# A change to a kernel

A Trainium2 kernel in Tile for eight cores. Each change is traced through the code before it is run; then its result is given, and at the end why.

## The inputs

From the reference program:

~~~python
kernel_name = 'mk_adaln_d1_jaxref_r8_79fd5a'
_drawn_inputs = setup_float32
def setup_float32(seed: int=0):
    np.random.seed(seed)
    _w = jnp.asarray
    def _L0_attn_setup():
        import jax, jax.numpy as jnp
        import numpy as np
        B, S, E = (2, 256, 128)
        H, W_SIZE = (16, 128)
        D = E // H
        key = jax.random.key(0)
        ks = jax.random.split(key, 7)
        std = 1.0 / np.sqrt(E)
        return {'x': jax.random.normal(ks[0], (B, S, E), dtype=jnp.float32), 'Wq': jax.random.normal(ks[1], (E, E), dtype=jnp.float32) * std, 'bq': jax.random.normal(ks[2], (E,), dtype=jnp.float32) * std, 'Wk': jax.random.normal(ks[3], (E, E), dtype=jnp.float32) * std, 'bk': jax.random.normal(ks[4], (E,), dtype=jnp.float32) * std, 'Wv': jax.random.normal(ks[5], (E, E), dtype=jnp.float32) * std, 'bv': jax.random.normal(ks[6], (E,), dtype=jnp.float32) * std}
    _L0_attn_in = _L0_attn_setup()
    def _L0_ffn_setup():
        import jax, jax.numpy as jnp
        import numpy as np
        D_MODEL = 128
        N_EXPERTS = 8
        TOP_K = 2
        FFN_HIDDEN = 4 * D_MODEL
        key = jax.random.key(0)
        ks = jax.random.split(key, 6)
        def xavier(k, shape):
            fan_in, fan_out = (shape[-2], shape[-1])
            lim = jnp.sqrt(6.0 / (fan_in + fan_out))
            return jax.random.uniform(k, shape, jnp.float32, -lim, lim)
        x = jax.random.normal(ks[0], (4, 256, D_MODEL), jnp.float32)
        w_gate = xavier(ks[1], (N_EXPERTS, D_MODEL))
        W1 = xavier(ks[2], (N_EXPERTS, D_MODEL, FFN_HIDDEN))
        b1 = jnp.zeros((N_EXPERTS, FFN_HIDDEN), jnp.float32)
        W2 = xavier(ks[3], (N_EXPERTS, FFN_HIDDEN, D_MODEL))
        b2 = jnp.zeros((N_EXPERTS, D_MODEL), jnp.float32)
        return {'x': x, 'w_gate': w_gate, 'W1': W1, 'b1': b1, 'W2': W2, 'b2': b2}
    _L0_ffn_in = _L0_ffn_setup()
    _L0_c = _w((lambda *s: np.random.randn(*s).astype(np.float32) * 0.05)(32, 128))
    _L0_wmod = _w((lambda *s: np.random.randn(*s).astype(np.float32) * 0.05)(128, 6 * 128) * 128 ** (-0.5))
    _d = {'L0_attn_x': _L0_attn_in['x'], 'L0_attn_Wq': _L0_attn_in['Wq'], 'L0_attn_bq': _L0_attn_in['bq'], 'L0_attn_Wk': _L0_attn_in['Wk'], 'L0_attn_bk': _L0_attn_in['bk'], 'L0_attn_Wv': _L0_attn_in['Wv'], 'L0_attn_bv': _L0_attn_in['bv'], 'L0_ffn_w_gate': _L0_ffn_in['w_gate'], 'L0_ffn_W1': _L0_ffn_in['W1'], 'L0_ffn_b1': _L0_ffn_in['b1'], 'L0_ffn_W2': _L0_ffn_in['W2'], 'L0_ffn_b2': _L0_ffn_in['b2'], 'L0_c': _L0_c, 'L0_wmod': _L0_wmod}
    _x0 = _d['L0_attn_x']
    _d['L0_attn_x'] = jax.random.normal(jax.random.fold_in(jax.random.key(0), 1), (32, 256, 128), dtype=_x0.dtype)
    del _x0
    return _d
def setup_float32(seed=0):
    import zlib
    import numpy as np
    out = dict(_drawn_inputs(seed))
    spreads = {'L0_ffn_b1': (0.0, 0.764), 'L0_ffn_b2': (0.0, 0.611)}
    factors = {'L0_attn_bq': 8.0, 'L0_attn_bk': 8.0, 'L0_attn_bv': 8.0}
    for name, (base, spread) in spreads.items():
        noise = np.random.default_rng([zlib.crc32(name.encode()), seed]).standard_normal(out[name].shape)
        drawn = base * np.exp(spread * noise) if base else spread * noise
        out[name] = jnp.asarray(drawn.astype(out[name].dtype))
    for name, factor in factors.items():
        out[name] = (out[name] * factor).astype(out[name].dtype)
    return out
def setup_inputs():
    return {k: jnp.asarray(v).astype(jnp.bfloat16) for k, v in setup_float32(0).items()}
~~~

## The kernel

This version passes the check below. Parts that the changes do not touch are left out, as marked.

~~~python
import concourse.bass as bass
from concourse import mybir
from concourse.bass import MemoryType
F32 = mybir.dt.float32
BF16 = mybir.dt.bfloat16
I32 = mybir.dt.int32
ALU = mybir.AluOpType
ACTF = mybir.ActivationFunctionType
ENG = mybir.EngineType
AXX = mybir.AxisListType.X
NB = 4
S = 256
E = 128
H = 16
D = 8
NX = 8
HC = 4
SCALE = float(D) ** -0.5
LIMIT = 128
def input_shard_spec():
    shard = ("core_a", "core_b", "hbm")
    return {"L0_attn_x": (shard, None, None), "L0_c": (shard, None)}
def kernel(tc, ins, outs):
    nc = tc.nc
    x, out = ins["L0_attn_x"], outs[0]
# ... lines 26 to 33 stand in the diff
    ):
        xn = cp.tile([128, 2, NB, E], BF16, name="xn")
        xr = cp.tile([128, NB, 2, E], BF16, name="xr")
        c_sb = cp.tile([NB, E], BF16, name="c_sb")
        wq_sb = cp.tile([128, 3, E], BF16, name="wq_sb")
        wmod_sb = cp.tile([128, 6, E], BF16, name="wmod_sb")
        w1_sb = cp.tile([128, NX, 512], BF16, name="w1_sb")
        w2_sb = cp.tile([128, NX * HC, E], BF16, name="w2_sb")
# ... lines 42 to 62 stand in the diff
        warm = cp.tile([128, 512], BF16, name="warm")
# ... lines 64 to 73 stand in the diff
        half8 = cp.tile([128, 8], F32, name="half8")
# ... lines 75 to 84 stand in the diff
        in_s = [True]
        def tps(dtype=F32, shape=(128, 512), name="t"):
            if in_s[0]:
                return ps_s.tile(list(shape), dtype, name=name, tag="s")
            return ps_t.tile(list(shape), dtype, name=name, tag="t")
        def dummy(n, ap):
            for _ in range(n):
                nc.tensor.matmul(ap, warm[:, 0:128], warm[:], start=True, stop=True)
        warm_ps = ps_o.tile([128, 512], F32, name="warm_ps", tag="o")
        dummy(5, warm_ps[:])
        pc = tps(BF16, (128, 8), name="p_c")
        nc.tensor.transpose(pc[:, 0:NB], c_sb[:], ident[0:NB, 0:NB])
        th_ = cp.tile([128, NB], F32, name="th_")
        nc.scalar.activation(th_[:], pc[:, 0:NB], ACTF.Tanh, scale=0.5)
        silu2 = cp.tile([128, NB], BF16, name="silu2")
        def stats2(srcs, tag):
            n = len(srcs)
            st = wp.tile([128, n, 6], F32, name="st", tag="st" + tag)
            mv = wp.tile([128, n, 2], F32, name="mv", tag="mv" + tag)
            rs = wp.tile([128, n], F32, name="rs", tag="rs" + tag)
            for i, s in enumerate(srcs):
                nc.vector.bn_stats(st[:, i, :], s)
            for i in range(n):
                nc.vector.bn_aggr(mv[:, i, :], st[:, i, :])
            nc.vector.tensor_scalar(rs[:], mv[:, :, 1], 1e-5, None, ALU.add)
            return mv, rs
        def rsqrt(rs):
            n = rs.shape[1]
            nc.gpsimd.tensor_tensor(rs[:], rs[:], half8[:, 0:n], ALU.pow)
        def weight_T(i):
            p = tps(BF16, (128, 128), name="p_w")
            nc.tensor.transpose(p[:], wq_sb[:, i, :], ident[:])
# ... lines 117 to 125 stand in the diff
            rsqrt(ln0[k][1])
            if k == 0:
                nc.vector.scalar_tensor_tensor(silu2[:], th_[:], 1.0, pc[:, 0:NB], ALU.add, ALU.mult)
        pm = tps(F32, (128, 6, NB), name="pm")
        for n in range(6):
# ... lines 131 to 146 stand in the diff
        hT = cp.tile([128, NB, S], BF16, name="hT")
        def ln1_z(th, k, mv, rs):
            z = wp.tile([128, 2, E], BF16, name="z1", tag="z1%d" % k)
            for i in range(2):
                nc.vector.tensor_scalar(z[:, i, :], xn[:, th, 2 * k + i, :], mv[:, i, 0:1], rs[:, i : i + 1], ALU.subtract, ALU.mult)
            return z
        def ln1_T(z):
            p = tps(BF16, (128, 2, 128), name="p_z")
            for i in range(2):
                nc.tensor.transpose(p[:, i, :], z[:, i, :], ident[:])
            return p
        def ln1_evac(th, k, p, act):
            for i in range(2):
                b = 2 * k + i
                dst = hT[:, b, th * 128 : th * 128 + 128]
                if act:
                    nc.scalar.activation(dst, p[:, i, :], ACTF.Identity, scale=mod[:, 1, b : b + 1], bias=mod[:, 0, b : b + 1])
                else:
                    nc.vector.tensor_scalar(dst, p[:, i, :], mod[:, 1, b : b + 1], mod[:, 0, b : b + 1], ALU.mult, ALU.add)
# ... lines 166 to 215 stand in the diff
        gates = cp.tile([128, 2, NB, E], F32, name="gates")
# ... lines 217 to 274 stand in the diff
            nc.vector.tensor_tensor(x1[:, bs, :, cols], x1[:, bs, :, cols], xr[:, bs, :, cols], ALU.add)
        def guard(dst):
            rv = recs[:].rearrange("p g x -> p (g x)")
            g1 = wp.tile([128, 128], F32, name="g1_")
            nc.vector.tensor_scalar(g1[:], rv, 1e-30, None, ALU.is_ge)
            g2 = wp.tile([128, 128], F32, name="g2_")
# ... lines 281 to 318 stand in the diff
            mv, rs = stats2([x1[:, c, r, :] for c, r in tiles], "b")
            yield
            rsqrt(rs)
            yield
            z = wp.tile([128, 4, E], BF16, name="z2", tag="z2")
            for i, (c, r) in enumerate(tiles):
                nc.vector.tensor_scalar(z[:, i, :], x1[:, c, r, :], mv[:, i, 0:1], rs[:, i : i + 1], ALU.subtract, ALU.mult)
            yield
            p = tps(BF16, (128, 4, 128), name="p_z2")
            for i in range(4):
                nc.tensor.transpose(p[:, i, :], z[:, i, :], ident[:])
            for i, c in enumerate(cs):
                nc.vector.tensor_scalar(h2T[:, c, :], p[:, 2 * i : 2 * i + 2].rearrange("p a b -> p (a b)"), mod[:, 4, c : c + 1], mod[:, 3, c : c + 1], ALU.mult, ALU.add)
            yield
            pl = tps(F32, (128, 4, NX), name="p_l")
            for i, (c, r) in enumerate(tiles):
                nc.tensor.matmul(pl[:, i, :], h2T[:, c, r * 128 : (r + 1) * 128], wgT[:], start=True, stop=True)
            lg = wp.tile([128, 4, NX], F32, name="lg")
            nc.vector.tensor_copy(lg[:], pl[:])
            m8 = wp.tile([128, 4, 8], F32, name="m8")
# ... lines 339 to 341 left out
            df = wp.tile(sh4, F32, name="df")
            nc.vector.tensor_tensor(df[:], lg[:], m8[:, :, 0:1].to_broadcast(sh4), ALU.subtract)
            sel = wp.tile(sh4, F32, name="sel")
            nc.vector.tensor_tensor(sel[:], lg[:], m8[:, :, 1:2].to_broadcast(sh4), ALU.is_ge)
            yield
            tt = wp.tile(sh4, F32, name="tt")
            nc.scalar.activation(tt[:], df[:], ACTF.Tanh, scale=0.5)
            yield
            den = wp.tile(sh4, F32, name="den")
            nc.vector.tensor_scalar(den[:], tt[:], -1.0, 1.0, ALU.mult, ALU.add)
            nc.vector.reciprocal(den[:], den[:])
            ex = wp.tile(sh4, F32, name="ex")
            nc.vector.scalar_tensor_tensor(ex[:], tt[:], 1.0, den[:], ALU.add, ALU.mult)
            sm = wp.tile([128, 4, 1], F32, name="sm")
            nc.vector.reduce_sum(sm[:], ex[:], axis=AXX)
            nc.vector.reciprocal(sm[:], sm[:])
            nc.vector.tensor_tensor(ex[:], ex[:], sel[:], ALU.mult)
            nc.vector.tensor_tensor(cw[:, cs[0] : cs[1] + 1].rearrange("p a r e -> p (a r) e"), ex[:], sm[:].to_broadcast(sh4), ALU.mult)
            yield
# ... lines 361 to 363 left out
        def small_T():
            p = tps(BF16, (128, 64), name="p_sm")
            nc.tensor.transpose(p[:, 0:32], b1_sb[:], ident[0:32, 0:32])
            nc.tensor.transpose(p[:, 32:40], wg_sb[:], ident[0:NX, 0:NX])
            nc.vector.tensor_copy(smal[:, 0:40], p[:, 0:40])
            nc.vector.tensor_copy(wgT[:], smal[:, 32:40])
        def gate_rows():
            g2 = mod[:, 2::3, :]
            sg = cp.tile([128, 2, NB], F32, name="g_sg")
            nc.vector.tensor_scalar(sg[:], g2, 0.0, 0.5, ALU.is_ge, ALU.subtract)
            ab = cp.tile([128, 2, NB], F32, name="g_ab")
            nc.vector.tensor_tensor(ab[:], g2, sg[:], ALU.mult)
            gc = cp.tile([128, 2, NB], F32, name="g_c")
            nc.vector.tensor_scalar(ab[:], ab[:], 4.0, 0.5, ALU.mult, ALU.max)
            nc.vector.tensor_tensor(gc[:], ab[:], sg[:], ALU.mult)
            hi = cp.tile([128, 2, NB], BF16, name="g_hi")
            nc.vector.tensor_copy(hi[:], gc[:])
            lo = cp.tile([128, 2, NB], BF16, name="g_lo")
            nc.vector.tensor_tensor(lo[:], gc[:], hi[:], ALU.subtract)
            yield
            for i in range(2):
                for hb in range(2):
                    p = tps(F32, (128, 2, 128), name="p_gt")
                    for b in range(2):
                        for k, part in enumerate((hi, lo)):
# ... lines 389 to 398 stand in the diff
            for _, rs in stats:
                rsqrt(rs)
# ... lines 401 to 442 stand in the diff
        nc.gpsimd.memset(obs[0][:, 4 * E : NC0], 1.0)
        accs, pys, gs_of, phs = {}, {}, {}, {}
        def ffn_bias(half):
            cwb = wp.tile([128, 4, NX], BF16, name="cwb")
            nc.vector.tensor_copy(cwb[:], cw[:, 2 * half : 2 * half + 2].rearrange("p a r e -> p (a r) e"))
            pcw = tps(BF16, (128, 512), name="p_cw")
            for t in range(4):
                nc.tensor.transpose(pcw[0:NX, t * 128 : (t + 1) * 128], cwb[:, t, :], ident[:])
            cwT = wp.tile([NX, 512], BF16, name="cwT")
            nc.vector.tensor_copy(cwT[:], pcw[0:NX, :])
            yield
            pb = tps(F32, (128, 4, E), name="p_b")
            for t in range(4):
                nc.tensor.matmul(pb[:, t, :], cwT[:, t * 128 : (t + 1) * 128], b2_sb[:], start=True, stop=True)
            nc.vector.tensor_tensor(accs[half][:], accs[half][:], pb[:], ALU.add)
            yield
        def g1(half, e, hp):
            rhs = h2T[:, 2 * half : 2 * half + 2, :].rearrange("p a b -> p (a b)")
            ph = ps_s.tile([128, 2, 512], F32, name="p_h", tag="s")
            phs[(half, e, hp)] = ph
            for k in range(2):
                hc = hp * 2 + k
                nc.tensor.matmul(ph[:, k, :], w1_sb[:, e, hc * 128 : (hc + 1) * 128], rhs, start=True, stop=True)
        def gelu(half, e, hp):
            ph = phs.pop((half, e, hp))
            for k in range(2):
                hc = hp * 2 + k
                g = gp.tile([128, 512], BF16, name="g")
                nc.scalar.activation(g[:], ph[:, k, :], ACTF.Gelu, bias=b1T[:, e * HC + hc : e * HC + hc + 1])
                gs_of.setdefault((half, e), []).append(g)
        def g2(half, e, part):
            pool, tag = ((ps_o, "o"), (ps_t, "t"))[part]
            py, gs = pool.tile([128, 2, E], F32, name="p_y", tag=tag), gs_of[(half, e)]
            if e == 0 and part == 0:
                accs[half] = wp.tile([128, 4, E], F32, name="acc")
            acc = accs[half]
            for t in (2 * part, 2 * part + 1):
                for hc in range(HC):
                    nc.tensor.matmul(py[:, t % 2, :], gs[hc][:, t * 128 : (t + 1) * 128], w2_sb[:, e * HC + hc, :], start=(hc == 0), stop=(hc == HC - 1))
            for t in (2 * part, 2 * part + 1):
                wcol = cw[:, 2 * half + t // 2, t % 2, e : e + 1]
                if e == 0:
                    nc.vector.tensor_scalar(acc[:, t, :], py[:, t % 2, :], wcol, None, ALU.mult)
                else:
                    nc.vector.scalar_tensor_tensor(acc[:, t, :], py[:, t % 2, :], wcol, acc[:, t, :], ALU.mult, ALU.add)
        def finish_half(half):
            acc = accs[half]
            for bi in range(2):
                av = acc[:, 2 * bi : 2 * bi + 2, :]
                nc.vector.tensor_tensor(av, av, gates[:, 1, half * 2 + bi, :][:, None, :].to_broadcast([128, 2, E]), ALU.mult)
                nc.vector.tensor_tensor(obs[half][:, bi * 256 : bi * 256 + 256].rearrange("p (r e) -> p r e", r=2), av, x1[:, half * 2 + bi], ALU.add)
        ov = out.rearrange("(k h b) (p r) e -> h p k b r e", k=8, h=2, r=2)
        def gather(half):
            ev, iv = everys[half][:], obs[half][:]
            with tc.collective(replica_groups=[list(range(8))], shared_outs=[ev], sems=1) as cc:
                (recv,) = cc.sems
                cc.remote_dma_broadcast_einops(ev, iv, remote_sem=recv, repeat="R p f -> S p R f")
                cc.wait_inc(recv, 16, acquire=[ev])
# ... lines 501 to 507 stand in the diff
        pz = ln1_T(z1)
        dummy(2, warm_alt[:])
# ... lines 510 to 562 stand in the diff
        halfsteps = [(half, e, hp) for half in range(2) for e in range(NX) for hp in range(2)]
        g1(*halfsteps[0])
        pend = []
        for k, (half, e, hp) in enumerate(halfsteps):
            gelu(half, e, hp)
            if k + 1 < len(halfsteps):
                g1(*halfsteps[k + 1])
            if k < 3:
                next(st_post[0], None)
            if k >= 2:
                ph, pe, _ = halfsteps[k - 2]
                g2(ph, pe, hp)
                if pe == NX - 1 and hp == 1:
                    finish_half(ph)
                    gather(ph)
            if 3 <= k:
                next(b0, None)
            if 3 <= k:
                next(post1, None)
            if 20 <= k:
                next(b1, None)
            if k == 30:
                ok8 = wp.tile([128, 1], BF16, name="ok8")
                nc.vector.tensor_reduce(ok8[:], everys[0][:, :, 4 * E], AXX, ALU.min)
                pg = tps(F32, (128, 8), name="p_g")
                nc.tensor.matmul(pg[0:1, 0:1], ok8[:], ones1[:], start=True, stop=True)
                fl = wp.tile([1, 1], I32, name="fl")
# ... lines 590 to 596 left out
        with tc.If(good < LIMIT):
            safe_attention()
            for pr in range(2):
                residual(slice(2 * pr, 2 * pr + 2), slice(0, E))
                for _ in post(pr):
                    pass
            for half in range(2):
                for e in range(NX):
                    gs_of.pop((half, e), None)
# ... lines 606 to 610 left out
                for _ in ffn_bias(half):
# ... lines 612 to 614 left out
~~~

## The check

Each version is built for the chip and then run in the instruction-level simulator with its race detector on. The run must end, and the outputs must be finite and agree with the reference within bounds. A version can fail by a data race, a semaphore race, a deadlock, NaN or inf, wrong values, a read of memory that it has not written, or a refusal by the build. The simulator fills memory that was never written with NaN and refuses most reads of bytes that still belong to an earlier tile. Tile gives a tile its slot at its first write; tiles of one tag take their slots in the order in which the code first writes them, while other ready work may be reordered; a deadlock over slots is found when the kernel is built. The race detector takes semaphore waits and drains, with what follows from them, as order. Queue order serves between TensorE's matmuls and transposes, except in the row-tile case below; on another engine it does not order a compute instruction's write after an earlier compute instruction's read, whatever the distance. It also counts as data races, when nothing orders them, two engines on one PSUM bank and 32-partition quadrant, reads included; two matmuls from different row tiles of one tiling mode into one bank and quadrant; and two Pool instructions in which different Q7 cores both read or both write the same 16 partitions, the cores being counted from each operand's start partition. A wait on an engine's compute instruction covers its earlier compute instructions. Most reads of SBUF or PSUM bytes last written under another tensor's name are refused, padding included.

## Change 1, to the kernel above

~~~diff
--- before.py
+++ after.py
@@ -26,8 +26,9 @@
     with (
         tc.sbuf_pool(name="const", bufs=1) as cp,
         tc.sbuf_pool(name="work", bufs=2) as wp,
-        tc.sbuf_pool(name="probs", bufs=7) as pp,
+        tc.sbuf_pool(name="probs", bufs=12) as pp,
         tc.sbuf_pool(name="gel", bufs=10) as gp,
+        tc.tile_pool(name="dr", bufs=1, space=MemoryType.DRAM) as dp,
         tc.psum_pool(name="ps_s", bufs=3) as ps_s,
         tc.psum_pool(name="ps_o", bufs=1) as ps_o,
         tc.psum_pool(name="ps_t", bufs=1) as ps_t,
@@ -42,21 +43,21 @@
         b1_sb = cp.tile([NX * HC, 128], BF16, name="b1_sb")
         b2_sb = cp.tile([NX, E], BF16, name="b2_sb")
         wg_sb = cp.tile([NX, E], BF16, name="wg_sb")
-        b16 = cp.tile([16, 3, D], BF16, name="b16")
+        bq16 = cp.tile([16, D], BF16, name="bq16")
+        bk4 = cp.tile([4, 32], BF16, name="bk4")
+        bv1 = cp.tile([1, E], BF16, name="bv1")
         xv = x.rearrange("b (i p) e -> i p b e", p=128)
         nc.sync.dma_start(out=xn[:, 0], in_=xv[0])
         nc.scalar.dma_start(out=c_sb[:], in_=ins["L0_c"][:, :])
         nc.scalar.dma_start(out=wmod_sb[:], in_=ins["L0_wmod"].rearrange("k (n e) -> k n e", n=6))
-        for i, n in ((1, "k"), (0, "q"), (2, "v")):
-            nc.sync.dma_start(out=b16[:, i, :], in_=ins["L0_attn_b" + n].rearrange("(g d) -> g d", d=D))
+        for i, n, t in ((1, "k", bk4), (0, "q", bq16), (2, "v", bv1)):
+            nc.sync.dma_start(out=t[:], in_=ins["L0_attn_b" + n].rearrange("(g d) -> g d", d=t.shape[1]))
             nc.sync.dma_start(out=wq_sb[:, i, :], in_=ins["L0_attn_W" + n][:, :])
         nc.sync.dma_start(out=xn[:, 1], in_=xv[1])
         nc.sync.dma_start(out=xr[:], in_=x.rearrange("b (p r) e -> p b r e", r=2))
         nc.sync.dma_start(out=wg_sb[:], in_=ins["L0_ffn_w_gate"][:, :])
         nc.sync.dma_start(out=b1_sb[:], in_=ins["L0_ffn_b1"].rearrange("e (h p) -> (e h) p", p=128))
         nc.sync.dma_start(out=b2_sb[:], in_=ins["L0_ffn_b2"][:, :])
-        nc.sync.dma_start(out=w1_sb[:], in_=ins["L0_ffn_W1"].rearrange("e d h -> d e h"))
-        nc.sync.dma_start(out=w2_sb[:], in_=ins["L0_ffn_W2"].rearrange("e (h p) d -> p (e h) d", p=128))
         ident = cp.tile([128, 128], BF16, name="ident")
         nc.gpsimd.memset(ident[:], 0.0)
         nc.gpsimd.affine_select(out=ident[:], in_=ident[:], pattern=[[-1, 128]], compare_op=ALU.not_equal, fill=1.0, base=0, channel_multiplier=1)
@@ -64,10 +65,8 @@
         nc.vector.memset(warm[:], 0.0)
         scr = cp.tile([128, 1], F32, name="scr")
         nc.scalar.activation(scr[:], warm[:, 0:1], ACTF.Exp)
-        wpad = cp.tile([128, 3, 16, 32], BF16, name="wpad")
-        nc.vector.memset(wpad[:], 0.0)
-        bpad = cp.tile([16, 3, 4, 32], BF16, name="bpad")
-        nc.vector.memset(bpad[:], 0.0)
+        wqr = cp.tile([128, 16, 4, D], BF16, name="wqr")
+        wkv = cp.tile([128, 2, E], BF16, name="wkv")
         e16 = cp.tile([16, 16, 64], BF16, name="e16")
         nc.vector.memset(e16[:], 0.0)
         nc.gpsimd.affine_select(out=e16[:], in_=e16[:], pattern=[[-1, 16], [0, 64]], compare_op=ALU.not_equal, fill=1.0, base=0, channel_multiplier=1)
@@ -75,10 +74,16 @@
         nc.vector.memset(half8[:], -0.5)
         ones1 = cp.tile([128, 1], BF16, name="ones1")
         nc.vector.memset(ones1[:], 1.0)
-        vT = cp.tile([128, S, H], BF16, name="vT")
         qT = cp.tile([128, S, H], BF16, name="qT")
         kT = cp.tile([128, S, H], BF16, name="kT")
-        v_sb = cp.tile([128, NB, H, 2, 9], BF16, name="v_sb")
+        v_sb = [cp.tile([128, NB, 8, 2, 32], BF16, name="v_sb%d" % i) for i in range(2)]
+        for t in v_sb:
+            nc.vector.memset(t[:], 0.0)
+            nc.vector.memset(t[:, :, :, :, 8:9], 1.0)
+        ones_r = cp.tile([1, 128], BF16, name="ones_r")
+        nc.vector.memset(ones_r[:], 1.0)
+        mask4 = cp.tile([128, 4], F32, name="mask4")
+        nc.vector.tensor_reduce(mask4[:], ident[:].rearrange("p (c g d) -> p g c d", c=4, d=D), mybir.AxisListType.XY, ALU.add)
         m01 = cp.tile([128, 2, S], F32, name="m01")
         ms = tc.manual_schedule(engines={ENG.PE, ENG.Activation, ENG.DVE, ENG.Pool})
         ms.__enter__()
@@ -117,9 +122,9 @@
             return p
         dummy(3, warm_ps[:])
         pk = weight_T(1)
-        nc.scalar.copy(wpad[:, 1, :, 0:D], pk[:].rearrange("p (g d) -> p g d", d=D))
+        nc.scalar.copy(wkv[:, 0], pk[:])
         pq = weight_T(0)
-        nc.scalar.copy(wpad[:, 0, :, 0:D], pq[:].rearrange("p (g d) -> p g d", d=D))
+        nc.scalar.copy(wqr[:], pq[:].rearrange("p (g d) -> p g d", d=D)[:, :, None, :].to_broadcast([128, 16, 4, D]))
         ln0 = []
         for k in range(2):
             ln0.append(stats2([xn[:, 0, b, :] for b in (2 * k, 2 * k + 1)], "a%d" % k))
@@ -131,16 +136,20 @@
             nc.tensor.matmul(pm[:, n, :], wmod_sb[:, n, :], silu2[:], start=True, stop=True)
         dummy(2, warm_ps[:])
         mod = cp.tile([128, 6, NB], F32, name="mod")
-        bsp = cp.tile([128, 3, 16], F32, name="bsp")
-        def bias_pad(i):
-            nc.vector.tensor_copy(bpad[:, i, :, 0:D], b16[:, i, :][:, None, :].to_broadcast([16, 4, D]))
+        bsp = cp.tile([128, 16], F32, name="bsp")
+        bkd = cp.tile([128, 4], F32, name="bkd")
+        bqp = cp.tile([16, 16, D], BF16, name="bqp")
+        bkp = cp.tile([4, 4, 32], BF16, name="bkp")
+        def bias_pad():
+            nc.vector.tensor_copy(bqp[:], bq16[:][:, None, :].to_broadcast([16, 16, D]))
+            nc.vector.tensor_copy(bkp[:], bk4[:][:, None, :].to_broadcast([4, 4, 32]))
         def bias_setup():
-            pbs = tps(F32, (128, 3, 16), name="p_bs")
-            for i in (0, 1, 2):
-                nc.tensor.matmul(pbs[:, i, :], bpad[:, i].rearrange("g c d -> g (c d)"), ident[0:16, 0:16], start=True, stop=True)
-            nc.vector.tensor_copy(bsp[:], pbs[:])
+            pbs = tps(F32, (128, 32), name="p_bs")
+            nc.tensor.matmul(pbs[:, 0:4], bkp[:].rearrange("g c d -> g (c d)"), ident[0:4, 0:4], start=True, stop=True)
+            nc.tensor.matmul(pbs[:, 16:32], bqp[:].rearrange("g c d -> g (c d)"), ident[0:16, 0:16], start=True, stop=True)
+            nc.vector.tensor_copy(bkd[:], pbs[:, 0:4])
+            nc.vector.tensor_copy(bsp[:], pbs[:, 16:32])
         def late_consts():
-            nc.gpsimd.memset(v_sb[:, :, :, :, 8:9], 1.0)
             nc.gpsimd.memset(m01[:], 1.0)
             nc.gpsimd.affine_select(out=m01[:], in_=m01[:], pattern=[[-1, 2], [1, S]], compare_op=ALU.is_ge, fill=0.0, base=128, channel_multiplier=-2)
             nc.gpsimd.affine_select(out=m01[:], in_=m01[:], pattern=[[1, 2], [-1, S]], compare_op=ALU.is_gt, fill=0.0, base=128, channel_multiplier=2)
@@ -166,50 +175,57 @@
         z0 = ln1_z(0, 0, *ln0[0])
         nc.vector.tensor_scalar(mod[:], pm[:], 0.5, None, ALU.mult)
         nc.vector.tensor_scalar(mod[:, 1::3, :], mod[:, 1::3, :], 1.0, None, ALU.add)
-        bias_pad(1)
+        bias_pad()
         z1 = ln1_z(0, 1, *ln0[1])
-        bias_pad(0)
-        bias_pad(2)
         in_s[0] = False
         warm_alt = ps_s.tile([128, 512], F32, name="warm_alt", tag="s")
-        pk0 = [ps_t.tile([128, 8, 64], F32, name="p_k0", tag="t"), ps_o.tile([128, 8, 64], F32, name="p_k1", tag="o")]
+        pq0 = [ps_t.tile([128, 8, 64], F32, name="p_q0", tag="t"), ps_o.tile([128, 8, 64], F32, name="p_q1", tag="o")]
         in_s[0] = True
-        QKV = (qT, kT, vT)
-        def spread_mm(p, i, tq, gh, first):
+        def rows(ch, q):
+            if ch < 2:
+                return hT[:, q, ch * 64 : ch * 64 + 64]
+            return hT[:, 2 * (ch - 2) + q % 2, 128 + (q // 2) * 64 : 192 + (q // 2) * 64]
+        def bias_mm(p, gh):
+            for c in range(4):
+                nc.tensor.matmul(p[32 * c : 32 * c + 32].rearrange("p g t -> p (g t)"), bqp[:, 0:4].rearrange("g c d -> g (c d)"), e16[:, gh * 8 : gh * 8 + 8, :].rearrange("p g t -> p (g t)"), start=True, stop=False)
+        def q_mm(p, ch, gh, first):
             for gi in range(8):
-                for c in range(NB):
-                    nc.tensor.matmul(p[32 * c : 32 * c + 32, gi, :], wpad[:, i, gh * 8 + gi, :], hT[:, c, tq * 64 : tq * 64 + 64], start=first, stop=first or gi == 7)
-        def bias_mm(p, i, gh):
-            for c in range(NB):
-                nc.tensor.matmul(p[32 * c : 32 * c + 32].rearrange("p g t -> p (g t)"), bpad[:, i, c, :], e16[:, gh * 8 : gh * 8 + 8, :].rearrange("p g t -> p (g t)"), start=True, stop=False)
-        def spread_out(p, i, tq, gh, eng):
-            dst = QKV[i][:, tq * 64 : tq * 64 + 64, gh * 8 : gh * 8 + 8].rearrange("p t g -> p g t")
-            if eng == "a":
+                for q in range(4):
+                    nc.tensor.matmul(p[32 * q : 32 * q + 32, gi, :], wqr[:, gh * 8 + gi].rearrange("p a d -> p (a d)"), rows(ch, q), start=first, stop=first or gi == 7)
+        def q_out(p, ch, gh, act):
+            dst = qT[:, ch * 64 : ch * 64 + 64, gh * 8 : gh * 8 + 8].rearrange("p t g -> p g t")
+            if act:
                 nc.scalar.copy(dst, p)
             else:
-                nc.vector.tensor_tensor(dst, p, bsp[:, i, gh * 8 : gh * 8 + 8][:, :, None].to_broadcast([128, 8, 64]), ALU.add)
-        def spread(i, tq, gh, eng="v"):
-            p = tps(F32, (128, 8, 64), name="p_sp")
-            if eng == "a":
-                bias_mm(p, i, gh)
-            spread_mm(p, i, tq, gh, eng != "a")
-            spread_out(p[:], i, tq, gh, eng)
-        def v_heads(tq):
-            pv = tps(F32, (128, 256), name="p_v")
-            for k in range(8):
-                h, jb = tq * 4 + k // 2, k % 2
-                nc.tensor.matmul(
-                    pv[:, k * 32 : (k + 1) * 32],
-                    vT[:, h * 16 + jb * 8 : h * 16 + jb * 8 + 8, :].rearrange("p t g -> p (t g)"),
-                    ident[:].rearrange("p (c x) -> p c x", c=4)[:, :, 0:8],
-                    start=True, stop=True,
-                )
-            nc.vector.tensor_copy(
-                v_sb[:, :, tq * 4 : tq * 4 + 4, :, 0:8].rearrange("p c h j d -> p c (h j) d"),
-                pv[:].rearrange("p (k c d) -> p c k d", c=4, d=8),
-            )
+                nc.vector.tensor_tensor(dst, p, bsp[:, gh * 8 : gh * 8 + 8][:, :, None].to_broadcast([128, 8, 64]), ALU.add)
+        def q_chunk(ch, gh):
+            p = tps(F32, (128, 8, 64), name="p_q")
+            q_mm(p, ch, gh, True)
+            q_out(p[:], ch, gh, False)
+        def k_chunk(ch):
+            p = tps(F32, (128, 4, 64), name="p_k")
+            for G in range(4):
+                for q in range(4):
+                    nc.tensor.matmul(p[32 * q : 32 * q + 32, G, :], wkv[:, 0, G * 32 : G * 32 + 32], rows(ch, q), start=True, stop=True)
+            for G in range(4):
+                nc.vector.scalar_tensor_tensor(
+                    kT[:, ch * 64 : ch * 64 + 64, G * 4 : G * 4 + 4], p[:, G, :, None].to_broadcast([128, 64, 4]), bkd[:, G : G + 1],
+                    mask4[:][:, None, :].to_broadcast([128, 64, 4]), ALU.add, ALU.mult)
+        v_dr = [dp.tile([NB, 128, E], BF16, name="v_dr%d" % i) for i in range(2)]
+        v_nat = [cp.tile([128, NB, E], BF16, name="v_nat%d" % i) for i in range(2)]
+        def v_proj(th, act):
+            p = tps(F32, (128, NB, E), name="p_v")
+            nc.tensor.matmul(p[:], ones_r[:], bv1[:][:, None, :].to_broadcast([1, NB, E]), start=True, stop=False)
+            for c in range(NB):
+                nc.tensor.matmul(p[:, c, :], hT[:, c, th * 128 : th * 128 + 128], wkv[:, 1], start=False, stop=c == NB - 1)
+            if act:
+                nc.scalar.copy(v_nat[th][:], p[:])
+            else:
+                nc.vector.tensor_copy(v_nat[th][:], p[:])
+            nc.sync.dma_start(out=v_dr[th][:].rearrange("c t e -> t c e"), in_=v_nat[th][:])
+            nc.sync.dma_start(out=v_sb[th][:].rearrange("p c k j x -> p (c k j) x")[:, :, 0:D], in_=v_dr[th][:].rearrange("c (k t) (g d) -> (t g) (c k) d", t=8, d=D))
         at = cp.tile([128, NB, 2, E], F32, name="at")
-        recs = cp.tile([128, 4, 32], F32, name="recs")
+        recs = cp.tile([128, 8, 16], F32, name="recs")
         x1 = cp.tile([128, NB, 2, E], F32, name="x1")
         h2T = cp.tile([128, NB, S], BF16, name="h2T")
         cw = cp.tile([128, NB, 2, NX], F32, name="cw")
@@ -217,58 +233,70 @@
         qv = qT[:].rearrange("p t g -> p (t g)")
         kv = kT[:].rearrange("p t g -> p (t g)")
         one_reg = nc.gpsimd.to_reg(1.0)
-        units = [(pr, 0, h) for h in range(8) for pr in range(2)] + [(pr, 1, h) for pr in range(2) for h in range(8, 16)]
-        st_ps, st_P, st_o, st_post = {}, {}, {}, []
-        def emit_qk(us, warmer=0):
-            for u in us:
+        NS = 16
+        st_ps, st_P, st_post = {}, {}, []
+        def emit_qk(s):
+            for u in (2 * s, 2 * s + 1):
                 st_ps[u] = ps_s.tile([128, 2, 2, S], F32, name="s_ps", tag="s")
-            if warmer:
-                nc.tensor.matmul(st_ps[us[0]][:].rearrange("p a b c -> p (a b c)")[:, 0:warmer], warm[:, 0:128], warm[:, 0:warmer], start=True, stop=True)
             for jb in range(2):
-                for u in us:
-                    pr, th, h = units[u]
-                    for ci in range(2):
-                        c = pr * 2 + ci
-                        nc.tensor.matmul(
-                            st_ps[u][:, ci, jb, :],
-                            kv[32 * c : 32 * c + 32, h * 256 + jb * 128 : h * 256 + jb * 128 + 128],
-                            qv[32 * c : 32 * c + 32, h * 256 : h * 256 + 256],
-                            start=True, stop=True,
-                        )
+                for q in range(4):
+                    nc.tensor.matmul(
+                        st_ps[2 * s + q // 2][:, q % 2, jb, :],
+                        kv[32 * q : 32 * q + 32, s * 256 + jb * 128 : s * 256 + jb * 128 + 128],
+                        qv[32 * q : 32 * q + 32, s * 256 : s * 256 + 256],
+                        start=True, stop=True,
+                    )
         def emit_exp(u):
             P = pp.tile([128, 2, 2, S], BF16, name="P")
             st_P[u] = P
             nc.scalar.activation(P[:], st_ps.pop(u)[:], ACTF.Exp, scale=SCALE)
             nc.gpsimd.affine_select(out=P[:, :, 0, 128:256], in_=P[:, :, 0, 128:256], pattern=[[0, 2], [-1, 128]], compare_op=ALU.is_ge, fill=one_reg, base=0, channel_multiplier=1)
             nc.gpsimd.affine_select(out=P[:, :, 1, 0:128], in_=P[:, :, 1, 0:128], pattern=[[0, 2], [1, 128]], compare_op=ALU.is_gt, fill=one_reg, base=0, channel_multiplier=-1)
-        def group_of(u):
-            pr, th, h = units[u]
-            return h // 4 if th == 0 else 2 + pr
-        def emit_pv(u):
-            pr, th, h = units[u]
-            g = group_of(u)
-            if u == 0 or group_of(u - 1) != g:
-                o = ps_o.tile([128, 288], F32, name="o_ps", tag="o")
-                st_o[g] = o[:].rearrange("p (x h d) -> p x h d", x=8 if th == 0 else 4, d=9)
-            o = st_o[g]
-            hh = h % 4 if th == 0 else h % 8
-            P = st_P.pop(u)
-            Pv = P[:].rearrange("p c j (i r) -> p c j r i", r=2)
-            for ci in range(2):
-                for r in range(2):
-                    x = 4 * (pr if th == 0 else 0) + 2 * ci + r
-                    for jb in range(2):
-                        nc.tensor.matmul(o[:, x, hh, :], Pv[:, ci, jb, r, :], v_sb[:, pr * 2 + ci, h, jb, :], start=(jb == 0), stop=(jb == 1))
-            if u + 1 == len(units) or group_of(u + 1) != g:
-                n, nh = (8, 4) if th == 0 else (4, 8)
-                rec = recs[:, g].rearrange("p (x h) -> p x h", x=n)
-                nc.vector.reciprocal(rec, o[:, :, :, 8])
-                cols = slice(g * 32, g * 32 + 32) if th == 0 else slice(64, 128)
-                bs = slice(0, 4) if th == 0 else slice(2 * pr, 2 * pr + 2)
-                nc.vector.tensor_tensor(
-                    at[:, bs, :, cols].rearrange("p c r (h d) -> p (c r) h d", d=D),
-                    o[:, :, :, 0:8], rec[:, :, :, None].to_broadcast([128, n, nh, D]), ALU.mult)
-                residual(bs, cols)
+        def v_of(s, q, jb):
+            if s < 8:
+                return v_sb[0][:, q, s, jb, :]
+            pr, k = (s - 8) // 4, s % 4
+            return v_sb[1][:, 2 * pr + q % 2, 4 * (q // 2) + k, jb, :]
+        oo_of, oT_of = {}, {}
+        def emit_pv(s):
+            if s % 2 == 0:
+                oo_of[s // 2] = ps_o.tile([128, 512], F32, name="o_ps", tag="o")
+            o = oo_of[s // 2]
+            for jb in range(2):
+                for q in range(4):
+                    nc.tensor.matmul(o[32 * q : 32 * q + 32, 0:256], v_of(s, q, jb), st_P[2 * s + q // 2][:, q % 2, jb, :], start=(jb == 0), stop=(jb == 1))
+            for u in (2 * s, 2 * s + 1):
+                st_P.pop(u)
+            oT = wp.tile([128, 256], BF16, name="oT")
+            nc.vector.tensor_copy(oT[:], o[:, 0:256])
+            oT_of[s] = oT
+        sel9 = ident[:].rearrange("p (q x) -> p q x", q=4)[:, :, 0:9]
+        def emit_t(s):
+            oT, g = oT_of.pop(s), s // 2
+            o = oo_of[g][:, 256:400].rearrange("p (t q r d) -> p t q r d", t=2, q=4, r=2)
+            for r in range(2):
+                nc.tensor.matmul(o[:, s % 2, :, r, :], oT[:, r::2], sel9, start=True, stop=True)
+            if s % 2 == 0:
+                return
+            rec = recs[:, g].rearrange("p (t q r) -> p t q r", t=2, q=4)
+            nc.vector.reciprocal(rec, o[:, :, :, :, 8])
+            for t in range(2):
+                h0 = s - 1 + t
+                if s < 8:
+                    dst = at[:, :, :, h0 * D : h0 * D + D].rearrange("p c r d -> p (c r) d")
+                    src, rc, sh = o[:, t].rearrange("p q r d -> p (q r) d"), rec[:, t].rearrange("p q r -> p (q r)"), [128, 8, D]
+                    nc.vector.tensor_tensor(dst, src[:, :, 0:8], rc[:, :, None].to_broadcast(sh), ALU.mult)
+                else:
+                    pr, k = (h0 - 8) // 4, h0 % 4
+                    dst = at[:, 2 * pr : 2 * pr + 2, :, 64:128].rearrange("p c r (hh k d) -> p hh (c r) k d", hh=2, d=D)[:, :, :, k, :]
+                    src, rc = o[:, t].rearrange("p (hh c) r d -> p hh (c r) d", hh=2), rec[:, t].rearrange("p (hh c) r -> p hh (c r)", hh=2)
+                    nc.vector.tensor_tensor(dst, src[:, :, :, 0:8], rc[:, :, :, None].to_broadcast([128, 2, 4, D]), ALU.mult)
+            if s % 4 == 3:
+                if s < 8:
+                    residual(slice(0, 4), slice((s // 4) * 32, (s // 4) * 32 + 32))
+                else:
+                    pr = (s - 8) // 4
+                    residual(slice(2 * pr, 2 * pr + 2), slice(64, 128))
         def residual(bs, cols):
             n, nb = cols.stop - cols.start, bs.stop - bs.start
             nc.vector.tensor_tensor(x1[:, bs, :, cols], at[:, bs, :, cols], gates[:, 0, bs, cols][:, :, None, :].to_broadcast([128, nb, 2, n]), ALU.mult)
@@ -281,38 +309,44 @@
             nc.vector.scalar_tensor_tensor(g2[:], rv, 1e20, g1[:], ALU.is_le, ALU.mult)
             nc.vector.tensor_reduce(dst, g2[:], AXX, ALU.min)
         def safe_attention():
-            with tc.For_i(0, H, 1) as h:
-                qs = wp.tile([128, S], BF16, name="qs")
-                nc.vector.tensor_copy(qs[:], qv[:, bass.ds(h * 256, 256)])
-                ks = wp.tile([128, S], BF16, name="ks")
-                nc.vector.tensor_copy(ks[:], kv[:, bass.ds(h * 256, 256)])
-                vs = wp.tile([128, NB, 1, 2, 9], BF16, name="vs")
-                nc.vector.tensor_copy(vs[:], v_sb[:, :, bass.ds(h, 1), :, :])
-                for c in range(NB):
-                    s = tps(F32, (128, 2, S), name="f_s")
-                    for r in range(2):
-                        nc.tensor.matmul(s[:, r, :], qs[32 * c : 32 * c + D, r::2], ks[32 * c : 32 * c + D, :], start=True, stop=True)
-                    sm = wp.tile([128, 2, S], F32, name="f_sm")
-                    nc.vector.tensor_tensor(sm[:], s[:], m01[:], ALU.mult)
-                    nm = wp.tile([128, 2], F32, name="f_nm")
-                    nc.vector.reduce_max(nm[:], sm[:], axis=AXX)
-                    nc.vector.tensor_scalar(nm[:], nm[:], -SCALE, None, ALU.mult)
-                    Pf = wp.tile([128, 2, S], BF16, name="f_P")
-                    for r in range(2):
-                        nc.scalar.activation(Pf[:, r, :], sm[:, r, :], ACTF.Exp, bias=nm[:, r : r + 1], scale=SCALE)
-                    pt = tps(BF16, (128, 2, 2, 128), name="f_pt")
-                    for r in range(2):
-                        for jb in range(2):
-                            nc.tensor.transpose(pt[:, r, jb, :], Pf[:, r, jb * 128 : jb * 128 + 128], ident[:])
-                    PT = wp.tile([128, 2, 2, 128], BF16, name="f_PT")
-                    nc.vector.tensor_copy(PT[:], pt[:])
-                    po = tps(F32, (128, 2, 16), name="f_o")
-                    for r in range(2):
-                        for jb in range(2):
-                            nc.tensor.matmul(po[:, r, 0:9], PT[:, r, jb, :], vs[:, c, 0, jb, :], start=(jb == 0), stop=(jb == 1))
-                    fr = wp.tile([128, 2, 1], F32, name="f_r")
-                    nc.vector.reciprocal(fr[:], po[:, :, 8:9])
-                    nc.vector.tensor_tensor(at[:, c, :, bass.ds(h * 8, 8)], po[:, :, 0:8], fr[:].to_broadcast([128, 2, D]), ALU.mult)
+            for s0, n in ((0, 8), (8, 4), (12, 4)):
+                with tc.For_i(0, n, 1) as k:
+                    qs = wp.tile([128, S], BF16, name="qs")
+                    nc.vector.tensor_copy(qs[:], qv[:, bass.ds(k * 256 + s0 * 256, 256)])
+                    ks = wp.tile([128, S], BF16, name="ks")
+                    nc.vector.tensor_copy(ks[:], kv[:, bass.ds(k * 256 + s0 * 256, 256)])
+                    for q in range(4):
+                        if s0 == 0:
+                            c, vv, h8 = q, v_sb[0][:, q : q + 1, bass.ds(k, 1)], k * 8
+                        else:
+                            c, hh = (s0 - 8) // 2 + q % 2, q // 2
+                            vv, h8 = v_sb[1][:, c : c + 1, bass.ds(k + 4 * hh, 1)], k * 8 + (64 + 32 * hh)
+                        vs = wp.tile([128, 1, 1, 2, 32], BF16, name="vs")
+                        nc.vector.tensor_copy(vs[:], vv)
+                        s = tps(F32, (128, 2, S), name="f_s")
+                        for r in range(2):
+                            nc.tensor.matmul(s[:, r, :], qs[32 * q : 32 * q + 32, r::2], ks[32 * q : 32 * q + 32, :], start=True, stop=True)
+                        sm = wp.tile([128, 2, S], F32, name="f_sm")
+                        nc.vector.tensor_tensor(sm[:], s[:], m01[:], ALU.mult)
+                        nm = wp.tile([128, 2], F32, name="f_nm")
+                        nc.vector.reduce_max(nm[:], sm[:], axis=AXX)
+                        nc.vector.tensor_scalar(nm[:], nm[:], -SCALE, None, ALU.mult)
+                        Pf = wp.tile([128, 2, S], BF16, name="f_P")
+                        for r in range(2):
+                            nc.scalar.activation(Pf[:, r, :], sm[:, r, :], ACTF.Exp, bias=nm[:, r : r + 1], scale=SCALE)
+                        pt = tps(BF16, (128, 2, 2, 128), name="f_pt")
+                        for r in range(2):
+                            for jb in range(2):
+                                nc.tensor.transpose(pt[:, r, jb, :], Pf[:, r, jb * 128 : jb * 128 + 128], ident[:])
+                        PT = wp.tile([128, 2, 2, 128], BF16, name="f_PT")
+                        nc.vector.tensor_copy(PT[:], pt[:])
+                        po = tps(F32, (128, 2, 16), name="f_o")
+                        for r in range(2):
+                            for jb in range(2):
+                                nc.tensor.matmul(po[:, r, 0:9], PT[:, r, jb, :], vs[:, 0, 0, jb, 0:9], start=(jb == 0), stop=(jb == 1))
+                        fr = wp.tile([128, 2, 1], F32, name="f_r")
+                        nc.vector.reciprocal(fr[:], po[:, :, 8:9])
+                        nc.vector.tensor_tensor(at[:, c, :, bass.ds(h8, 8)], po[:, :, 0:8], fr[:].to_broadcast([128, 2, D]), ALU.mult)
         def post(pr):
             cs = (2 * pr, 2 * pr + 1)
             tiles = [(c, r) for c in cs for r in range(2)]
@@ -389,10 +423,6 @@
                             nc.tensor.matmul(p[:, b, :], part[:, i, 2 * hb + b : 2 * hb + b + 1].to_broadcast([128, 128]), ident[:], start=(k == 0), stop=(k == 1))
                     nc.vector.tensor_copy(gates[:, i, 2 * hb : 2 * hb + 2], p[:])
                     yield
-        vdone = set()
-        def vh(tq):
-            v_heads(tq)
-            vdone.add(tq)
         def ln_th1():
             stats = [stats2([xn[:, 1, b, :] for b in (2 * k, 2 * k + 1)], "a%d" % k) for k in range(2)]
             yield
@@ -401,42 +431,31 @@
             yield
             zs = [ln1_z(1, k, *stats[k]) for k in range(2)]
             yield
-            for k in range(2):
-                ln1_evac(1, k, ln1_T(zs[k]), False)
-            yield
-        def pair(i, tq):
-            def f():
-                for gh in range(2):
-                    spread(i, tq, gh)
-            return f
+            ln1_evac(1, 0, ln1_T(zs[0]), False)
+            yield
+            ln1_evac(1, 1, ln1_T(zs[1]), False)
+            yield
         l1, gr = ln_th1(), gate_rows()
+        def nx(g):
+            return lambda: next(g)
+        def big_weights():
+            nc.sync.dma_start(out=w1_sb[:], in_=ins["L0_ffn_W1"].rearrange("e d h -> d e h"))
+            nc.sync.dma_start(out=w2_sb[:], in_=ins["L0_ffn_W2"].rearrange("e (h p) d -> p (e h) d", p=128))
         bg = {
-            0: [lambda: spread(2, 0, 1), lambda: next(l1)],
-            1: [lambda: vh(0), lambda: next(l1)],
-            2: [lambda: next(l1), lambda: spread(1, 1, 0)],
-            3: [lambda: next(l1)],
-            4: [lambda: spread(1, 1, 1)],
-            5: [lambda: spread(0, 1, 0), lambda: next(gr)],
-            6: [lambda: spread(0, 1, 1)],
-            7: [lambda: next(gr), lambda: spread(2, 1, 0)],
-            8: [lambda: next(gr), lambda: spread(2, 1, 1)],
-            9: [lambda: vh(1), lambda: spread(1, 2, 0)],
-            10: [lambda: spread(1, 2, 1)],
-            11: [lambda: spread(0, 2, 0)],
-            12: [lambda: spread(0, 2, 1)],
-            13: [lambda: spread(1, 3, 0)],
-            14: [lambda: spread(1, 3, 1)],
-            15: [lambda: spread(0, 3, 0)],
-            16: [lambda: spread(0, 3, 1), lambda: spread(2, 2, 0)],
-            17: [lambda: spread(2, 2, 1)],
-            18: [lambda: vh(2)],
-            19: [lambda: spread(2, 3, 0)],
-            20: [lambda: spread(2, 3, 1)],
-            21: [lambda: vh(3)],
-            22: [small_T],
-            23: [lambda: next(gr)],
-            24: [lambda: next(gr)],
+            0: [lambda: k_chunk(1), nx(l1)],
+            1: [nx(l1), lambda: q_chunk(1, 0), nx(l1)],
+            2: [lambda: q_chunk(1, 1)],
+            3: [nx(l1), nx(l1), lambda: v_proj(1, False), big_weights],
+            4: [lambda: k_chunk(2), nx(gr)],
+            5: [lambda: q_chunk(2, 0)],
+            6: [lambda: q_chunk(2, 1), nx(gr), nx(gr)],
+            7: [small_T],
+            8: [lambda: k_chunk(3)],
+            9: [lambda: q_chunk(3, 0)],
+            10: [lambda: q_chunk(3, 1)],
+            11: [nx(gr), nx(gr)],
         }
+        pv_at = {3: [0], 4: [1], 5: [2], 6: [3], 7: [4, 5], 8: [6], 9: [7], 10: [8], 11: [9], 12: [10, 11], 13: [12], 14: [13], 15: [14]}
         NC0 = 4 * E + 2
         obs = [cp.tile([128, NC0 if hf == 0 else 4 * E], BF16, name="ob%d" % hf) for hf in range(2)]
         everys = [cp.tile([128, 8, NC0 if hf == 0 else 4 * E], BF16, name="every%d" % hf) for hf in range(2)]
@@ -501,7 +520,7 @@
             for b in range(2):
                 nc.sync.dma_start(out=ov[half][:, :, b].rearrange("p k r e -> p k (r e)"), in_=everys[half][:, :, b * 256 : b * 256 + 256])
         for gh in range(2):
-            bias_mm(pk0[gh], 1, gh)
+            bias_mm(pq0[gh], gh)
         pz = ln1_T(z0)
         dummy(1, warm_alt[:])
         ln1_evac(0, 0, pz, True)
@@ -510,53 +529,38 @@
         ln1_evac(0, 1, pz, False)
         bias_setup()
         pvw = weight_T(2)
-        nc.scalar.copy(wpad[:, 2, :, 0:D], pvw[:].rearrange("p (g d) -> p g d", d=D))
+        nc.scalar.copy(wkv[:, 1], pvw[:])
+        k_chunk(0)
         for gh in range(2):
-            spread_mm(pk0[gh], 1, 0, gh, False)
-            spread_out(pk0[gh][:], 1, 0, gh, "a")
-            pq0 = ps_s.tile([128, 8, 64], F32, name="p_q0", tag="s")
-            spread_mm(pq0, 0, 0, gh, True)
-            spread_out(pq0[:], 0, 0, gh, "v")
-        spread(2, 0, 0)
+            q_mm(pq0[gh], 0, gh, False)
+            q_out(pq0[gh][:], 0, gh, True)
+        v_proj(0, True)
         late_consts()
         in_s[0] = False
-        pd = ps_o.tile([128, 512], F32, name="warm_o", tag="o")
-        dummy(3, pd[:])
-        emit_qk((0, 1), 512)
-        dummy(2, pd[:])
-        NU = len(units)
-        pvn = 0
-        def pv_upto(lim):
-            nonlocal pvn
-            while pvn <= lim and units[pvn][2] // 4 in vdone:
-                emit_pv(pvn)
-                pvn += 1
-        for u in range(NU):
-            emit_exp(u)
-            if u < 15:
-                if u % 2 == 1:
-                    emit_qk((u + 1, u + 2), 512)
-            elif u == 15:
-                emit_qk((16,))
-                emit_qk((17,))
-            elif u + 2 < NU:
-                emit_qk((u + 2,), 512)
-            if u < 17:
-                if u % 2 == 1:
-                    pv_upto(u - 2)
-            elif u == 24:
-                pv_upto(23)
-            else:
-                pv_upto(u - 2)
-            for f in bg.get(u, ()):
+        emit_qk(0)
+        tq = []
+        for s in range(NS):
+            emit_exp(2 * s)
+            emit_exp(2 * s + 1)
+            if s + 1 < NS:
+                emit_qk(s + 1)
+            for v in pv_at.get(s, ()):
+                if tq:
+                    emit_t(tq.pop())
+                emit_pv(v)
+                tq.append(v)
+            for f in bg.get(s, ()):
                 f()
-            if u >= 26:
+            if s >= 14:
                 if not st_post:
                     st_post.append(post(0))
-                next(st_post[0], None)
-        while pvn < NU:
-            emit_pv(pvn)
-            pvn += 1
+                for _ in range(2):
+                    next(st_post[0], None)
+        for v in (15,):
+            emit_t(tq.pop())
+            emit_pv(v)
+            tq.append(v)
+        emit_t(tq.pop())
         in_s[0] = True
         guard(obs[0][:, 4 * E : 4 * E + 1])
         b0, b1, post1 = ffn_bias(0), ffn_bias(1), post(1)
~~~

### Trace

1. Hunk list.
- Pools: `probs` bufs 7 to 12; DRAM pool `dr` added.
- Loads: `b16` becomes `bq16`, `bk4`, `bv1`; the W1 and W2 loads move into `big_weights`.
- Constants: `wpad`, `bpad`, `vT` go; `wqr`, `wkv`, `ones_r`, `mask4` and two padded `v_sb` tiles come.
- Biases: `bqp`, `bkp`, `bsp`, `bkd`.
- Projections: `rows`, `q_mm`, `k_chunk`, `v_proj` with a DRAM bounce.
- Attention: 16 steps `s`, PV in column tiles into `o`, `emit_t` transposing through `sel9`; `recs` is [128,8,16].
- `safe_attention` becomes three loops.
- Schedule: `bg`, `pv_at`, two `post` steps per trip from s=14.

2. Bias loads: `d=t.shape[1]` gives [4,32], [16,8] and [1,128], matching the tiles. `pbs[:, 0:4]` receives bkp[G,m] = bk[32G + m%32]; `pbs[:, 16:32]` receives bq[8g + m%8]. The second start clears bits, not data, as the Trainium skill's PSUM page says, and only written columns are copied out.

3. Does the masked K give the same scores? `wqr` repeats each group's 8 channels four times, so qT[32q+8a+d,t,g] = q_d for every a. `k_chunk` puts channel 32G+8a+d on partition 32q+8a+d and stores (k+bkd)*mask4[p,g'] at column 4G+g'. `mask4` sums ident over c and d, so it is 1 only where a = g'. The 32-row contraction leaves exactly the 8 products of group 4G+g'. The STT has one PSUM input, an SBUF scalar and SBUF `mask4`, all starting at partition 0: legal.

4. Token map. Step s uses columns 256s, which are tokens of chunk s//4. For s=0..7, quadrant q is batch q and head s. For ch=2, q=3, `rows` gives batch 1, tokens 192..255, heads 12..15; s=9 then means head 13. `v_of(9,3,jb)` gives pr=0, k=1, batch 1, local head 5, which is head 13. For s=15, q=0: pr=1, batch 2, local head 3 = head 11; `rows(3,0)` starts at token 128, and k=3 gives head 11. They agree.

5. V path. The bias matmul has K=1, N=512, start=True; four start=False matmuls add into the columns whose bits it set. K=1 and K=128 are different tiling modes, so these are not two row tiles of one mode. The write to `v_dr` is token-major. The read has partition (t g) with t stride 128, g stride 8, a uniform merge; (c k) has strides 16384 and 1024 with k=16, also uniform. Token 16h+8j+t lands in [t*16+g, c, h, j], the key order of kT. Does anything order the second DMA after the first? The skill's DMA page says the queue does not; `v_dr[th]` is a pool tile, so the dependency tracker puts a semaphore wait between them. The zero memset of each v_sb tile precedes the DMA's 0:8 columns by the same tracking. Columns 8 and 9..31 hold 1 and 0, so no padding is unwritten. Each inner run is 16 B: 8192 runs over 16 engines, about 512 each, far below the limit.

6. QK banks. `st_ps[u]` is 4 KiB, and `[:, q%2]` is one bank. Row tile q writes only bank q%2 of tile 2s+q//2, for both jb. Two row tiles never share a bank in one tile; slot reuse waits for the exp that read the old tile. With three slots, step s holds two, both exps are emitted before `emit_qk(s+1)`, so no cycle.

7. PV accumulation. In quadrant q, jb=0 starts and jb=1 adds; between them only other quadrants are started. The output is [32,256] at partition 32q, K=128. P's keys are on partitions, queries along free: o[32q+d,i] results. `emit_t(0)` then writes columns 256.. with start=True in the same bank, after `oT` has copied 0:256, and both its groups are single matmuls. `emit_pv(1)` clears bits again but leaves that data. Does DVE read the bank while PE writes it? Both use one tile `o`, whose bank overlap is tracked.

8. Order of `o` slots: s=3 pv0; s=4 t0, pv1; s=5 t1, pv2. `emit_t(1)` emits all its reads before `emit_pv(2)` first writes the next `o`, so bufs=1 suffices. At s=7: t3, pv4, t4, pv5. At the end t14, pv15, t15. `oT` has at most two live tiles. P: before pv3 at s=6, tiles 6..13 live, 8 of 12 slots.

9. `emit_t` layouts: out[i,q,d] = oT[32q+d, 2i+r]; 2·4·2·9 = 144 columns, 256:400. `reciprocal` at odd s reads t=0 and t=1, both written. For s≥8, dst column is 64+32hh+8k+d, and q = 2hh+c in the source: consistent. recs is 8×16 = 128, fully written before `guard`. Rounding the unnormalised sum to bf16 adds about 0.2-0.4 percent, a small risk at router ties only.

10. Background order. `ln_th1` has five segments: nexts at s=0, 1, 1, 3, 3, so both evacuations precede `v_proj(1)` and `k_chunk(2)`. `emit_qk(4)` at s=3 follows chunk 1 (s=0..2); `emit_qk(8)` at s=7 follows chunk 2 (4..6); `emit_qk(12)` at s=11 follows chunk 3 (8..10). `gr`: five nexts at 4, 6, 6, 11, 11; the first `residual`, in `emit_t(3)` at s=7, follows gates 0 for all batches.

11. Does `post(0)` finish in time with fewer nexts? Previously 6+3, now 4+3 = 7. Printed yields are seven: stats, rsqrt, z, h2T, sel, tt, cw. Nexts 3 and 4 at s=15 write h2T before `g1(*halfsteps[0])`; the seventh at k=2 writes `cw` just before `g2` reads it. Lines 339-341 and 361-363 are unseen; on the printed lines it fits exactly. Its x1 input is complete after `emit_t(11)` at s=13.

12. `safe_attention`: for s0=12, q=3: c=3, hh=1, local head k+4, column 8k+96 = 8(k+12). K=32 at partition 32q, one row tile per `f_s`. `vs` matches `vv`. Legal as printed.

13. Space: growth is roughly 24-14 KiB for P, plus about 13 KiB of new tiles, less 14 KiB removed; small. `big_weights` is issued at s=3, before any W1 read, and its readers wait through the tile.

14. Weighing: no fault was found. The riskiest new access is the v_sb load from `v_dr`, closed by the shared tile `v_dr[th]` in both DMA lines. The residual doubts are the exact seven-step count of `post` and the extra bf16 rounding. The forecast is a pass.

Verdict before the run: it passes the check (chance of passing: 77 in 100).

### Result

The version passed the check.

## Why change 1 passed

A near version read memory that it had not written, or went out of bounds:

~~~text
concourse.bass_interp.WorkerFailure: Worker process crashed during simulation: 1 (exit code 1), 2 (exit code 1), 3 (exit code 1), 4 (exit code 1), 5 (exit code 1), 6 (exit code 1), 7 (exit code 1), 8 (exit code 1)
Worker 1 raised RuntimeError: Attempt to read data for sbuf tensor h2T_253 (id: 55) accessed memory that's uninitialized
(The other workers' errors are in this exception's `raised`, and on stderr.)
~~~

From that version to this one:

~~~diff
--- before.py
+++ after.py
@@ -552,8 +552,9 @@
             for f in bg.get(s, ()):
                 f()
-            if s >= 13:
+            if s >= 14:
                 if not st_post:
                     st_post.append(post(0))
-                next(st_post[0], None)
+                for _ in range(2):
+                    next(st_post[0], None)
         for v in (15,):
             emit_t(tq.pop())
~~~

`post` is a generator that the kernel advances by hand. Its first four segments are printed in full: `stats2`, `rsqrt(rs)`, `z2`, then the transposes and the write of `h2T`. So the first read, `g1(*halfsteps[0])` through `rhs = h2T[...]`, needs four advances of `post(0)` before it. The code fixes this; Tile cannot supply a write that the program emits only later.

The near version advanced once per trip from `if s >= 13`: trips 13, 14 and 15 give three advances, ending at `z2`. The fourth came only from `next(st_post[0], None)` in trip k=0, after `g1(*halfsteps[0])` had been emitted. Its message names exactly that tile, an uninitialized read of `h2T`.

Here `if s >= 14` with `for _ in range(2):` gives two trips of two, four in all, and the fourth writes `h2T` before the first `g1`. The advances at k=0, 1 and 2 bring the total to seven. By the printed yields the seventh writes `cw`, ahead of the first `g2` in trip k=2. The later start is also safe for the input: `emit_t(11)`, whose `residual` completes `x1` for batches 0 and 1, is emitted at s=13.

The kernel before the change had six advances, at u=26 to 31, and so had slack.

On a chip. No chip run of this version is shown, and a pass in the simulator leaves that open.

The trace in hindsight. The forecast was right. Step 11 decided it: it counted four advances in the step loop and three after, and set them against the writes of `h2T` and `cw`. One detail there is loosely put: "Nexts 3 and 4 at s=15 write h2T" is true of the pair only. The third writes only `z2`; the fourth alone writes `h2T`, which is why three advances failed in the near version. The recounted figures of the other steps hold.

Step 11's count up to `cw` rested on the left-out lines between `m8` and `df`; the pass settles that no further advance was needed there. It also settles, for the check's inputs, the doubt about bf16 rounding of the unnormalised sums. Step 14 named the `v_sb` load from `v_dr` as the riskiest new access and put the seven-step count among the residual doubts, while the near run shows that the advance count was the tight place.

To carry over. When a change shortens a loop that advances a generator by hand, number the generator's yields and count the advances emitted before each first read of what it writes, here four before `g1` reads `h2T` and seven before `g2` reads `cw`.
